# A change to a kernel

A Trainium2 kernel in raw Bass for eight cores. Each change is traced through the code before it is run; then its result is given, and at the end why.

## The inputs

The reference program's inputs, by name, type and shape, before any split over the cores:

~~~text
x: float32 [1, 16, 2048, 2048]
L0_conv_w: float32 [1, 16, 16]
L0_conv_qw1: float32 [1, 2048, 1, 2, 16]
L0_conv_qw2: float32 [1, 2048, 1, 2, 16]
L0_conv_kw1: float32 [1, 2048, 1, 2, 16]
L0_conv_kw2: float32 [1, 2048, 1, 2, 16]
L0_conv_qdd: float32 [1, 2048, 1, 16]
L0_conv_kdd: float32 [1, 2048, 1, 16]
L1_conv_qw1: float32 [1, 2048, 1, 2, 16]
L1_conv_qw2: float32 [1, 2048, 1, 2, 16]
L1_conv_kw1: float32 [1, 2048, 1, 2, 16]
L1_conv_kw2: float32 [1, 2048, 1, 2, 16]
L1_conv_qdd: float32 [1, 2048, 1, 16]
L1_conv_kdd: float32 [1, 2048, 1, 16]
L1_conv_w: float32 [1, 16, 16]
~~~

## The kernel

This version passes the check below.

~~~python
from contextlib import ExitStack
import concourse.bass as bass
from concourse import mybir
ALU = mybir.AluOpType
ACT = mybir.ActivationFunctionType
AX = mybir.AxisListType
F32 = mybir.dt.float32
P = 128
LAYERS = 2
RANK = 2
CORES = 8
TB = 128
SB = 2
MATS = TB
BATCHES = TB // MATS
PIECES = 1
SIDE = 128
PAIRS = SIDE // SB
GROUP = 8
GROUPS = SIDE // GROUP
GROUP_PAIRS = GROUP // SB
STEP = 32
STEP_GROUPS = STEP // GROUP
STEP_PAIRS = STEP // SB
ROUNDS = SIDE // STEP
SLOTS = 3
RINGS = 2
K_SLOTS = 8
FIRSTS = RANK + 1
DEPTHS = {"dve": 4, "pool": 3}
WARMUPS = 28
PARTS = 2
LAG = 3
AHEAD = 3
LENT = 59
PHASES = (("k", 0), ("q", 0), ("q", 1), ("k", 1))
def build(nc, x, base, q_factors, k_factors, out):
    STRIPS, HALVES = x.shape[:2]
    M = base.shape[2]
    FACTORS = FIRSTS + RANK * M
    E = P // M
    BLOCKS = STRIPS // PAIRS
    PIECE = SIDE // E
    PIECE_PAIRS = PIECE // SB
    TILES = [(h, bl) for h in range(HALVES) for bl in range(BLOCKS)]
    STEPS = [(tile, p, r) for tile in range(len(TILES)) for p in range(len(PHASES)) for r in range(ROUNDS)]
    K_STEPS = [step for step, (_, p, _) in enumerate(STEPS) if PHASES[p][0] == "k"]
    assert x.shape[2] == 1 and TB == SIDE and STEP == 2 * PIECE
    early, late = range(PIECE), range(PIECE, STEP)
    items = {
        "dve": [("first", early)] + [("piece", (layer, bl)) for layer, bl in ((0, 0), (1, 0), (0, 1), (1, 1))],
        "pool": [("first", late)] + [("rows", (h, layer, r, those)) for h in range(HALVES) for layer in range(LAYERS)
                                     for r in range(ROUNDS) for those in (early, late)],
    }
    def chunks_of(step):
        if step == 0:
            return [("dve", range(0, 1)), ("act", range(1, 2)), ("dve", range(2, 3)), ("act", range(3, 4))]
        tile, p, _ = STEPS[step - 1]
        if p % 2 == 0:
            return [("dve", range(0, 2)), ("dve", range(2, 4))]
        if tile < BLOCKS:
            return [("act", range(0, 3)), ("dve", range(3, 4))]
        return [("act", range(0, 2)), ("pool", range(2, 3)), ("dve", range(3, 4))]
    with ExitStack() as ctx:
        def sb(name, shape):
            return ctx.enter_context(nc.sbuf_tensor(name, shape, F32))
        def sem(name):
            return ctx.enter_context(nc.semaphore(name))
        tiles_sb = [sb(f"tile{h}", [P, PAIRS, SIDE, SB]) for h in range(2)]
        ring = sb("ring", [P, RINGS, STEP, M, E])
        q_table = sb("q_table", [P, LAYERS, ROUNDS, STEP, M])
        k_table = sb("k_table", [P, K_SLOTS, STEP, M])
        pieces = sb("pieces", [P, 2, PIECE, M])
        ident = sb("ident", [P, P])
        same_e = sb("same_e", [P, E])
        same_m = sb("same_m", [P, M])
        same_m_of_piece = sb("same_m_of_piece", [P, M])
        base_sb = sb("base_sb", [P, LAYERS, M])
        warm = sb("warm", [P, 1])
        late_factors = sb("dve_factors", [P, 2, PIECE, FACTORS])
        pool_factors = sb("pool_factors", [P, DEPTHS["pool"], PIECE, FACTORS])
        diags = {b: sb(f"{b}_diag", [P, PIECE, M]) for b in items}
        columns = nc.dram_tensor("columns", [LAYERS, BLOCKS, E, M, PIECE * M], F32).ap()
        prod = ctx.enter_context(nc.psum_tensor("prod", [P, SLOTS, GROUP, P], F32))
        mask = ctx.enter_context(nc.psum_tensor("mask", [P, E], F32))
        idle = ctx.enter_context(nc.psum_tensor("idle", [P, P], F32))
        lent = tiles_sb[1][:, LENT:, :, :].rearrange("p a t w -> p (a t w)")
        early_factors = [lent[:, i * PIECE * FACTORS:(i + 1) * PIECE * FACTORS].rearrange("p (r f) -> p r f", f=FACTORS)
                         for i in range(2)]
        factors = {"dve": early_factors + [late_factors[:, i, :, :] for i in range(2)],
                   "pool": [pool_factors[:, i, :, :] for i in range(DEPTHS["pool"])]}
        def factors_of(b, i):
            if b == "dve" and i == DEPTHS[b]:
                return 2
            return i % DEPTHS[b]
        base_loaded = sem("base_loaded")
        x_loaded = [sem(f"x_loaded{c}") for c in range(GROUPS)]
        stored = [sem(f"stored{c}") for c in range(GROUPS)]
        factors_loaded = {b: [sem(f"{b}_factors_loaded{i}") for i in range(DEPTHS[b])] for b in items}
        ident_zero = sem("ident_zero")
        ident_ready = sem("ident_ready")
        masks_ready = sem("masks_ready")
        base_ready = sem("base_ready")
        warmed = sem("warmed")
        multiplied_out = {b: sem(f"{b}_multiplied_out") for b in items}
        summed = {b: sem(f"{b}_summed") for b in items}
        built = {b: sem(f"{b}_built") for b in items}
        saved = [sem(f"saved{i}") for i in range(LAYERS * BLOCKS)]
        k_loaded = [sem(f"k_loaded{i}") for i in range(K_SLOTS)]
        filled = {b: [sem(f"{b}_filled{i}") for i in range(RINGS)] for b in ("dve", "act", "pool")}
        multiplied = sem("multiplied")
        act_evac = sem("act_evac")
        dve_evac = sem("dve_evac")
        part_multiplied = sem("part_multiplied")
        part_added = sem("part_added")
        def group(tile, p, b):
            return (tile * len(PHASES) + p) * GROUPS + b
        def evacuated(tile, p, b):
            return (act_evac, dve_evac)[p % 2], (tile * 2 + p // 2) * GROUPS + b + 1
        def filled_by(step, slot):
            b = next(b for b, slots in chunks_of(step) if slot in slots)
            before = sum(o == b for s in range(step % RINGS, step, RINGS) for o, _ in chunks_of(s))
            those = [slots for o, slots in chunks_of(step) if o == b]
            return filled[b][step % RINGS], before + next(i for i, slots in enumerate(those) if slot in slots) + 1
        def wait_spread(eng, step):
            for _, slots in chunks_of(step):
                eng.wait_ge(*filled_by(step, slots[0]))
        def built_by(b, kind, what):
            return built[b], items[b].index((kind, what)) + 1
        def k_slot(step):
            return K_STEPS.index(step) % K_SLOTS
        def k_loads(step):
            return K_STEPS.index(step) // K_SLOTS + (k_slot(step) > 0)
        def table_of(step):
            tile, p, r = STEPS[step]
            kind, layer = PHASES[p]
            return k_table[:, k_slot(step), :, :] if kind == "k" else q_table[:, layer, r, :, :]
        def factor_dmas(b, i):
            return E if items[b][i][0] == "piece" else 1
        def factors_there(b, i):
            those = [o for o in range(i + 1) if factors_of(b, o) == factors_of(b, i)]
            return factors_loaded[b][factors_of(b, i)], sum(factor_dmas(b, o) for o in those) * 16
        def make(eng, b, i):
            kind, what = items[b][i]
            count = PIECE
            sums = sum(2 if o == "rows" else 1 for o, _ in items[b][:i])
            diag, factor = diags[b][:, :, :], factors[b][factors_of(b, i)]
            first = factor[:, :, :RANK].rearrange("p r (f o) -> p r f o", o=1).broadcast_to([P, count, RANK, M])
            of_diag = factor[:, :, RANK:FIRSTS].broadcast_to([P, count, M])
            second = factor[:, :, FIRSTS:].rearrange("p r (f n) -> p r f n", f=RANK)
            same = same_m_of_piece if kind == "piece" else same_m
            if kind == "first":
                entries = k_table[:, 0, what.start:what.stop, :]
            elif kind == "piece":
                entries = pieces[:, i % 2, :, :]
            else:
                h, layer, r, those = what
                entries = q_table[:, layer, r, those.start:those.stop, :]
            eng.wait_ge(*factors_there(b, i))
            if i:
                eng.wait_ge(built[b], i)
            eng.tensor_tensor(diag, same[:, :].rearrange("p (o n) -> p o n", o=1).broadcast_to([P, count, M]),
                              of_diag, ALU.mult).then_inc(multiplied_out[b], 1)
            eng.tensor_tensor(second, second, first, ALU.mult).then_inc(multiplied_out[b], 1)
            if kind == "piece" and i > 2:
                eng.wait_ge(saved[i - 3], 16)
            if kind == "rows":
                eng.wait_ge(base_ready, 1)
                eng.wait_ge(multiplied_out[b], i * 2 + 1)
                eng.tensor_tensor(diag, diag, base_sb[:, layer, :].rearrange("p (o n) -> p o n", o=1).broadcast_to(
                    [P, count, M]), ALU.add).then_inc(summed[b], 1)
                sums += 1
                if h:
                    wait_spread(eng, STEPS.index((h * BLOCKS - 1, PHASES.index(("q", layer)), r)))
            eng.wait_ge(multiplied_out[b], i * 2 + 2)
            eng.tensor_tensor(entries, second[:, :, 0, :], second[:, :, 1, :], ALU.add).then_inc(summed[b], 1)
            eng.wait_ge(summed[b], sums + 1)
            eng.tensor_tensor(entries, entries, diag, ALU.add).then_inc(built[b], 1)
        def ready_to_spread(eng, step, slots):
            tile, p, r = STEPS[step]
            if step >= RINGS:
                before = STEPS[step - RINGS]
                eng.wait_ge(multiplied, group(*before[:2], before[2] * STEP_GROUPS + slots[-1]) + 1)
            if step == 0:
                eng.wait_ge(built["dve" if slots[-1] * GROUP < late.start else "pool"], 1)
            elif PHASES[p][0] == "k":
                eng.wait_ge(k_loaded[k_slot(step)], k_loads(step) * 32)
            else:
                those = early if slots[-1] * GROUP < late.start else late
                eng.wait_ge(*built_by("pool", "rows", (TILES[tile][0], PHASES[p][1], r, those)))
        def matrices(slots):
            return slice(slots.start * GROUP, slots.stop * GROUP)
        def spread_e(step, slots, e):
            return ring[:, step % RINGS, matrices(slots), :, e], table_of(step)[:, matrices(slots), :]
        def spread_all(step, slots, of_e):
            shape = [P, len(slots) * GROUP, M, E]
            return (ring[:, step % RINGS, matrices(slots), :, :],
                    table_of(step)[:, matrices(slots), :].rearrange("p j (n o) -> p j n o", o=1).broadcast_to(shape),
                    of_e[:, :].rearrange("p (a b e) -> p a b e", a=1, b=1).broadcast_to(shape), ALU.mult)
        def tile_of(tile, p, b):
            kind, layer = PHASES[p]
            buf = tiles_sb[(tile + 1 - layer) % 2]
            if kind == "k":
                return buf[:, b * GROUP_PAIRS:(b + 1) * GROUP_PAIRS, :, :]
            return buf[:, :, b * GROUP:(b + 1) * GROUP, :]
        def products(tile, p, b):
            v = prod[:, group(tile, p, b) % SLOTS, :, :]
            if PHASES[p][0] == "k":
                return v.rearrange("p (a w) t -> p a t w", w=SB)
            return v.rearrange("p t (a w) -> p a t w", w=SB)
        part_pairs = GROUP_PAIRS // PARTS
        def in_parts(tile, p, b):
            return group(tile, p, b) >= group(len(TILES), 0, 0) - SLOTS
        def parts_of(b):
            first = (b - (GROUPS - SLOTS)) * PARTS + 1
            return [(first + i, slice(i * part_pairs, (i + 1) * part_pairs)) for i in range(PARTS)]
        block = ctx.enter_context(nc.Block())
        def load_factors(eng, b, i):
            kind, what = items[b][i]
            before = [o for o in range(i) if factors_of(b, o) == factors_of(b, i)]
            if before:
                eng.wait_ge(built[b], before[-1] + 1)
            there, loaded = factors[b][factors_of(b, i)], factors_loaded[b][factors_of(b, i)]
            if kind == "rows":
                h, layer, r, those = what
                first = r * STEP + those.start
                eng.dma_start(there.rearrange("p r f -> p (r f)"),
                              q_factors[layer, h, 0][:, first * FACTORS:(first + PIECE) * FACTORS]
                              ).then_inc(loaded, 16)
            elif kind == "first":
                eng.dma_start(there.rearrange("p (a w) f -> p a (w f)", w=SB),
                              k_factors[0, what.start // SB:what.stop // SB, 0, :, :].rearrange("a p f -> p a f")
                              ).then_inc(loaded, 16)
            else:
                layer, bl = what
                for share in range(E):
                    first = bl * PAIRS + share * PIECE_PAIRS
                    some = k_factors[layer, first:first + PIECE_PAIRS, 0, :, :].rearrange("a (m e) f -> e m a f", e=E)
                    eng.dma_start(there[share * M:(share + 1) * M, :, :].rearrange("p (a w) f -> p a (w f)", w=SB),
                                  some[0]).then_inc(loaded, 16)
        @block.sync
        def _(sp):
            def strips(of, tile, those):
                h, bl = TILES[tile]
                first = bl * PAIRS
                return of[first + those.start:first + those.stop, h, 0, :, :, :].rearrange("a p t w -> p a t w")
            def load_x(tile, c):
                those = slice(c * GROUP_PAIRS, (c + 1) * GROUP_PAIRS)
                sp.dma_start(tiles_sb[tile % 2][:, those, :, :], strips(x, tile, those)).then_inc(x_loaded[c], 16)
            def store(tile, c):
                first = c * GROUP_PAIRS
                if not in_parts(tile, 3, c):
                    sp.wait_ge(*evacuated(tile, 3, c))
                    sp.dma_start(strips(out, tile, slice(first, first + GROUP_PAIRS)), tile_of(tile, 3, c)
                                 ).then_inc(stored[c], 16)
                    return
                for n, part in parts_of(c):
                    sp.wait_ge(part_added, n)
                    sp.dma_start(strips(out, tile, slice(first + part.start, first + part.stop)),
                                 tile_of(tile, 3, c)[:, part, :, :]).then_inc(stored[c], 16)
            def save(n):
                layer, bl = items["dve"][n + 1][1]
                sp.wait_ge(built["dve"], n + 2)
                sp.dma_start(columns[layer, bl].rearrange("e m f -> (e m) f"),
                             pieces[:, (n + 1) % 2, :, :].rearrange("p r n -> p (r n)")).then_inc(saved[n], 16)
            def load_columns(i):
                step = K_STEPS[i]
                tile, p, r = STEPS[step]
                what = PHASES[p][1], TILES[tile][1]
                if i >= K_SLOTS:
                    wait_spread(sp, K_STEPS[i - K_SLOTS])
                sp.wait_ge(saved[items["dve"].index(("piece", what)) - 1], 16)
                for half in range(STEP // PIECE):
                    some = columns[what[0], what[1], r * (STEP // PIECE) + half]
                    sp.dma_start(k_table[:, i % K_SLOTS, half * PIECE:(half + 1) * PIECE, :].rearrange("p r n -> p (r n)"),
                                 some.rearrange("m (o f) -> m o f", o=1).broadcast_to([M, E, PIECE * M])
                                 ).then_inc(k_loaded[i % K_SLOTS], 16)
            def load_first_x(c):
                if c >= AHEAD:
                    sp.wait_ge(x_loaded[c - AHEAD], 16)
                load_x(0, c)
            load_factors(sp, "dve", 0)
            load_first_x(0)
            load_factors(sp, "pool", 0)
            load_first_x(1)
            sp.dma_start(base_sb[:, :, :], base.rearrange("l p n -> p l n")).then_inc(base_loaded, 16)
            load_first_x(2)
            load_factors(sp, "pool", 1)
            load_first_x(3)
            save(0)
            load_first_x(4)
            load_columns(1)
            load_first_x(5)
            load_columns(2)
            load_factors(sp, "pool", 2)
            load_first_x(6)
            load_columns(3)
            load_first_x(7)
            for c in range(8, GROUPS):
                load_first_x(c)
                if c % 2:
                    load_factors(sp, "pool", (c + 1) // 2 - 2)
            load_factors(sp, "dve", 2)
            load_factors(sp, "dve", 3)
            for i in range(7, 1 + 2 * LAYERS * ROUNDS):
                load_factors(sp, "pool", i)
            save(1)
            for i in range(K_SLOTS // 2, K_SLOTS):
                load_columns(i)
            load_factors(sp, "dve", 4)
            save(2)
            save(3)
            for step, (tile, p, r) in enumerate(STEPS):
                if p in (1, 2):
                    i = (2 * tile + p) * ROUNDS + r
                    if K_SLOTS <= i < len(K_STEPS):
                        load_columns(i)
                if p in (1, 2) and tile % BLOCKS == BLOCKS - 1 and tile + 1 < len(TILES):
                    for half in range(2):
                        load_factors(sp, "pool", 1 + ((TILES[tile + 1][0] * LAYERS + p - 1) * ROUNDS + r) * 2 + half)
                if p == 3:
                    for c in range(r * STEP_GROUPS, (r + 1) * STEP_GROUPS):
                        if tile + 1 == len(TILES):
                            store(tile, c)
                            continue
                        sp.wait_ge(multiplied, group(tile, p, c) + 1)
                        load_x(tile + 1, c)
                        if c >= LAG:
                            store(tile, c - LAG)
                    if r == ROUNDS - 1 and tile + 1 < len(TILES):
                        for c in range(GROUPS - LAG, GROUPS):
                            store(tile, c)
            for c in range(GROUPS):
                sp.wait_ge(stored[c], (len(TILES) + (PARTS - 1) * in_parts(len(TILES) - 1, 3, c)) * 16)
        @block.gpsimd
        def _(pool):
            pool.memset(ident[:, :], 0.0).then_inc(ident_zero, 1)
            pool.wait_ge(ident_zero, 1)
            pool.affine_select(out=ident[:, :], in_=ident[:, :], compare_op=ALU.not_equal, fill=1.0,
                               base=0, pattern=[[-1, P]], channel_multiplier=1).then_inc(ident_ready, 1)
            pool.wait_ge(masks_ready, 4)
            for i in range(len(items["pool"])):
                make(pool, "pool", i)
            for step in range(1, len(STEPS)):
                for b, slots in chunks_of(step):
                    if b == "pool":
                        ready_to_spread(pool, step, slots)
                        pool.tensor_tensor(*spread_all(step, slots, same_e)).then_inc(filled["pool"][step % RINGS], 1)
        @block.vector
        def _(dve):
            def spread(step, at=None):
                for i, (b, slots) in enumerate(chunks_of(step)):
                    if b == "dve" and at in (None, i):
                        ready_to_spread(dve, step, slots)
                        dve.tensor_tensor(*spread_all(step, slots, mask)).then_inc(filled["dve"][step % RINGS], 1)
            def evacuate(tile, p, b):
                there = tile_of(tile, p, b)
                if in_parts(tile, p, b):
                    for n, part in parts_of(b):
                        dve.wait_ge(part_multiplied, n)
                        dve.tensor_tensor(there[:, part, :, :], products(tile, p, b)[:, part, :, :],
                                          there[:, part, :, :], ALU.add).then_inc(part_added, 1)
                    return
                dve.wait_ge(multiplied, group(tile, p, b) + 1)
                dve.tensor_tensor(there, products(tile, p, b), there, ALU.add).then_inc(dve_evac, 1)
            dve.wait_ge(ident_ready, 1)
            dve.tensor_reduce(same_m[:, :], ident[:, :].rearrange("p (m e) -> p m e", e=E), AX.X, ALU.add
                              ).then_inc(masks_ready, 1)
            dve.tensor_reduce(same_e[:, :], ident[:, :].rearrange("p (m e) -> p e m", e=E), AX.X, ALU.add
                              ).then_inc(masks_ready, 1)
            dve.tensor_reduce(mask[:, :], ident[:, :].rearrange("p (m e) -> p e m", e=E), AX.X, ALU.add
                              ).then_inc(masks_ready, 1)
            dve.tensor_reduce(same_m_of_piece[:, :], ident[:, :].rearrange("p (e m) -> p m e", e=E), AX.X, ALU.add
                              ).then_inc(masks_ready, 1)
            dve.wait_ge(masks_ready, 4)
            make(dve, "dve", 0)
            spread(0, at=0)
            make(dve, "dve", 1)
            spread(0, at=2)
            dve.wait_ge(base_loaded, 16)
            dve.tensor_tensor(base_sb[:, :, :], base_sb[:, :, :],
                              same_m[:, :].rearrange("p (o n) -> p o n", o=1).broadcast_to([P, LAYERS, M]),
                              ALU.add).then_inc(base_ready, 1)
            for step, (tile, p, r) in enumerate(STEPS):
                if p % 2 == 0:
                    spread(step + 1)
                    if (tile, p) == (0, 2) and r < LAYERS * BLOCKS - 1:
                        make(dve, "dve", r + 2)
                    continue
                if r == 0:
                    dve.wait_ge(*evacuated(tile, p - 1, GROUPS - 1))
                for s in range(STEP_GROUPS):
                    evacuate(tile, p, r * STEP_GROUPS + s)
                    if s == 1 and step + 1 < len(STEPS):
                        spread(step + 1)
        @block.scalar
        def _(act):
            def spread(step, at=None):
                for i, (b, slots) in enumerate(chunks_of(step)):
                    if b == "act" and at in (None, i):
                        ready_to_spread(act, step, slots)
                        for e in range(E):
                            dst, src = spread_e(step, slots, e)
                            last = act.activation(dst, src, ACT.Copy, scale=same_e[:, e:e + 1])
                        last.then_inc(filled["act"][step % RINGS], 1)
            def evacuate(tile, p, b):
                if p == 0 and tile:
                    act.wait_ge(stored[b], tile * 16)
                if group(tile, p, b) == LENT // GROUP_PAIRS:
                    act.wait_ge(built["dve"], 2)
                act.wait_ge(multiplied, group(tile, p, b) + 1)
                act.activation(tile_of(tile, p, b), products(tile, p, b), ACT.Copy).then_inc(act_evac, 1)
            load_factors(act, "dve", 1)
            act.wait_ge(masks_ready, 4)
            act.activation(warm[:, :], same_e[:, :1], ACT.Copy).then_inc(warmed, 1)
            act.wait_ge(warmed, 1)
            spread(0)
            for step, (tile, p, r) in enumerate(STEPS):
                if p % 2 == 0:
                    for s in range(STEP_GROUPS):
                        evacuate(tile, p, r * STEP_GROUPS + s)
                elif step + 1 < len(STEPS):
                    spread(step + 1)
        @block.tensor
        def _(pe):
            pe.wait_ge(ident_ready, 1)
            for j in range(WARMUPS):
                pe.matmul(idle[:, :], ident[:, :], ident[:, :], start=True, stop=True)
            for step, (tile, p, r) in enumerate(STEPS):
                kind, layer = PHASES[p]
                src = tiles_sb[(tile + layer) % 2]
                for s in range(STEP_GROUPS):
                    b = r * STEP_GROUPS + s
                    g = group(tile, p, b)
                    if s in [slots[0] for _, slots in chunks_of(step)]:
                        pe.wait_ge(*filled_by(step, s))
                    if g >= SLOTS:
                        pe.wait_ge(*evacuated(*divmod((g - SLOTS) // GROUPS, len(PHASES)), (g - SLOTS) % GROUPS))
                    if p == 0:
                        pe.wait_ge(x_loaded[b], tile * 16 + 16)
                    if p == 2:
                        pe.wait_ge(*evacuated(tile, 1, b))
                    for j in range(GROUP):
                        at = b * GROUP + j
                        cols = src[:, at // SB, :, at % SB] if kind == "k" else src[:, :, at, :]
                        last = pe.matmul(prod[:, g % SLOTS, j, :], ring[:, step % RINGS, s * GROUP + j, :, :].rearrange(
                            "p n e -> p (n e)"), cols, start=True, stop=True)
                        if in_parts(tile, p, b) and (j + 1) % (part_pairs * SB) == 0:
                            last.then_inc(part_multiplied, 1)
                    if not in_parts(tile, p, b):
                        last.then_inc(multiplied, 1)
def kernel(**inputs):
    import numpy as np
    import concourse.bacc as bacc
    from concourse.bass_utils import run_bass_kernel_spmd
    _, M, T, S = inputs["x"].shape
    E = P // M
    HALVES = T // E // TB
    STRIPS = S // CORES // SB
    arrays = [{} for _ in range(CORES)]
    nc = bacc.Bacc("TRN2", target_bir_lowering=False, num_devices=1)
    def dram(name, every):
        for core, a in enumerate(every):
            arrays[core][name] = a
        return nc.dram_tensor(name, every[0].shape, F32, kind="ExternalInput").ap()
    def layers(part):
        return np.stack([np.asarray(inputs[f"L{l}_conv_{part}"]) for l in range(LAYERS)]).squeeze()
    def own(a):
        return [np.ascontiguousarray(c) for c in a]
    xs = np.asarray(inputs["x"]).reshape(M, E, HALVES, BATCHES, MATS, CORES, STRIPS, SB)
    x = dram("x_tiles", own(xs.transpose(5, 6, 2, 3, 0, 1, 4, 7).reshape(CORES, STRIPS, HALVES, BATCHES, P, MATS, SB)))
    base = dram("base", [np.repeat(layers("w"), E, axis=1)] * CORES)
    def factors(kind):
        first = np.concatenate([layers(kind + "w1"), layers(kind + "dd")[:, :, None]], axis=2)
        second = layers(kind + "w2")
        first = first.transpose(3, 0, 1, 2)
        second = np.broadcast_to(second.reshape(1, *second.shape[:2], RANK * M), (*first.shape[:3], RANK * M))
        return np.concatenate([first, second], axis=3)
    q = factors("q").reshape(M, LAYERS, E, HALVES, PIECES, -1).transpose(1, 3, 4, 0, 2, 5)
    q_factors = dram("q_factors", [np.ascontiguousarray(q).reshape(LAYERS, HALVES, PIECES, P, -1)] * CORES)
    k = factors("k").reshape(M, LAYERS, CORES, STRIPS, PIECES, -1).transpose(2, 1, 3, 4, 0, 5)
    k_factors = dram("k_factors", own(np.repeat(k, E, axis=4)))
    out = nc.dram_tensor("out_tiles", x.shape, F32, kind="ExternalOutput").ap()
    build(nc, x, base, q_factors, k_factors, out)
    r = run_bass_kernel_spmd(nc, arrays, core_ids=list(range(CORES)))
    ys = np.stack([r.results[c]["out_tiles"] for c in range(CORES)])
    ys = ys.reshape(CORES, STRIPS, HALVES, BATCHES, M, E, MATS, SB).transpose(4, 5, 2, 3, 6, 0, 1, 7)
    return np.ascontiguousarray(ys).reshape(1, M, T, S)
~~~

## The check

Each version is built for the chip and then run in the instruction-level simulator with its race detector on. The run must end, and the outputs must be finite and agree with the reference within bounds. A version can fail by a data race, a semaphore race, a deadlock, NaN or inf, wrong values, a read of memory that it has not written, or a refusal by the build. The simulator fills memory that was never written with NaN and refuses most reads of bytes that still belong to an earlier tile. The race detector takes semaphore waits and drains, with what follows from them, as order. Queue order serves between TensorE's matmuls and transposes, except in the row-tile case below; on another engine it does not order a compute instruction's write after an earlier compute instruction's read, whatever the distance. It also counts as data races, when nothing orders them, two engines on one PSUM bank and 32-partition quadrant, reads included; two matmuls from different row tiles of one tiling mode into one bank and quadrant; and two Pool instructions in which different Q7 cores both read or both write the same 16 partitions, the cores being counted from each operand's start partition. A wait on an engine's compute instruction covers its earlier compute instructions. Most reads of SBUF or PSUM bytes last written under another tensor's name are refused, padding included.

## Change 1, to the kernel above

~~~diff
--- before.py
+++ after.py
@@ -27,12 +27,12 @@
 RINGS = 2
 K_SLOTS = 8
 FIRSTS = RANK + 1
-DEPTHS = {"dve": 4, "pool": 3}
-WARMUPS = 28
+DEPTHS = {"dve": 3, "pool": 3}
+WARMUPS = 20
 PARTS = 2
 LAG = 3
 AHEAD = 3
-LENT = 59
+LENT = 57
 PHASES = (("k", 0), ("q", 0), ("q", 1), ("k", 1))
 def build(nc, x, base, q_factors, k_factors, out):
     STRIPS, HALVES = x.shape[:2]
@@ -48,13 +48,14 @@
     assert x.shape[2] == 1 and TB == SIDE and STEP == 2 * PIECE
     early, late = range(PIECE), range(PIECE, STEP)
     items = {
-        "dve": [("first", early)] + [("piece", (layer, bl)) for layer, bl in ((0, 0), (1, 0), (0, 1), (1, 1))],
-        "pool": [("first", late)] + [("rows", (h, layer, r, those)) for h in range(HALVES) for layer in range(LAYERS)
-                                     for r in range(ROUNDS) for those in (early, late)],
+        "dve": [("piece", (layer, bl)) for layer, bl in ((0, 0), (1, 0), (0, 1), (1, 1))],
+        "pool": [("rows", (h, layer, r, those)) for h in range(HALVES) for layer in range(LAYERS)
+                 for r in range(ROUNDS) for those in (early, late)],
     }
+    SENT_STEPS = 2
     def chunks_of(step):
         if step == 0:
-            return [("dve", range(0, 1)), ("act", range(1, 2)), ("dve", range(2, 3)), ("act", range(3, 4))]
+            return [("dve", range(slot, slot + 1)) for slot in range(STEP_GROUPS)]
         tile, p, _ = STEPS[step - 1]
         if p % 2 == 0:
             return [("dve", range(0, 2)), ("dve", range(2, 4))]
@@ -83,16 +84,15 @@
         columns = nc.dram_tensor("columns", [LAYERS, BLOCKS, E, M, PIECE * M], F32).ap()
         prod = ctx.enter_context(nc.psum_tensor("prod", [P, SLOTS, GROUP, P], F32))
         mask = ctx.enter_context(nc.psum_tensor("mask", [P, E], F32))
-        idle = ctx.enter_context(nc.psum_tensor("idle", [P, P], F32))
+        idle = ctx.enter_context(nc.psum_tensor("idle", [P, STEP * M], F32))
         lent = tiles_sb[1][:, LENT:, :, :].rearrange("p a t w -> p (a t w)")
-        early_factors = [lent[:, i * PIECE * FACTORS:(i + 1) * PIECE * FACTORS].rearrange("p (r f) -> p r f", f=FACTORS)
-                         for i in range(2)]
-        factors = {"dve": early_factors + [late_factors[:, i, :, :] for i in range(2)],
+        to_all = lent[:, :E * P]
+        first_factors = lent[:, E * P:E * P + PIECE * FACTORS].rearrange("p (r f) -> p r f", f=FACTORS)
+        factors = {"dve": [first_factors] + [late_factors[:, i, :, :] for i in range(2)],
                    "pool": [pool_factors[:, i, :, :] for i in range(DEPTHS["pool"])]}
         def factors_of(b, i):
-            if b == "dve" and i == DEPTHS[b]:
-                return 2
-            return i % DEPTHS[b]
+            return 1 if b == "dve" and i == DEPTHS[b] else i % DEPTHS[b]
+        sent_to = [idle[:, :], prod[:, SLOTS - 1, :GROUP // 2, :].rearrange("p j t -> p (j t)")]
         base_loaded = sem("base_loaded")
         x_loaded = [sem(f"x_loaded{c}") for c in range(GROUPS)]
         stored = [sem(f"stored{c}") for c in range(GROUPS)]
@@ -102,6 +102,9 @@
         masks_ready = sem("masks_ready")
         base_ready = sem("base_ready")
         warmed = sem("warmed")
+        to_all_ready = sem("to_all_ready")
+        sent = sem("sent")
+        sent_copied = sem("sent_copied")
         multiplied_out = {b: sem(f"{b}_multiplied_out") for b in items}
         summed = {b: sem(f"{b}_summed") for b in items}
         built = {b: sem(f"{b}_built") for b in items}
@@ -130,10 +133,12 @@
         def k_slot(step):
             return K_STEPS.index(step) % K_SLOTS
         def k_loads(step):
-            return K_STEPS.index(step) // K_SLOTS + (k_slot(step) > 0)
+            return K_STEPS.index(step) // K_SLOTS + (k_slot(step) >= SENT_STEPS)
         def table_of(step):
             tile, p, r = STEPS[step]
             kind, layer = PHASES[p]
+            if step == 0:
+                return sent_to[0].rearrange("p (r n) -> p r n", n=M)
             return k_table[:, k_slot(step), :, :] if kind == "k" else q_table[:, layer, r, :, :]
         def factor_dmas(b, i):
             return E if items[b][i][0] == "piece" else 1
@@ -143,15 +148,13 @@
         def make(eng, b, i):
             kind, what = items[b][i]
             count = PIECE
-            sums = sum(2 if o == "rows" else 1 for o, _ in items[b][:i])
+            sums = i * (2 if kind == "rows" else 1)
             diag, factor = diags[b][:, :, :], factors[b][factors_of(b, i)]
             first = factor[:, :, :RANK].rearrange("p r (f o) -> p r f o", o=1).broadcast_to([P, count, RANK, M])
             of_diag = factor[:, :, RANK:FIRSTS].broadcast_to([P, count, M])
             second = factor[:, :, FIRSTS:].rearrange("p r (f n) -> p r f n", f=RANK)
             same = same_m_of_piece if kind == "piece" else same_m
-            if kind == "first":
-                entries = k_table[:, 0, what.start:what.stop, :]
-            elif kind == "piece":
+            if kind == "piece":
                 entries = pieces[:, i % 2, :, :]
             else:
                 h, layer, r, those = what
@@ -162,8 +165,9 @@
             eng.tensor_tensor(diag, same[:, :].rearrange("p (o n) -> p o n", o=1).broadcast_to([P, count, M]),
                               of_diag, ALU.mult).then_inc(multiplied_out[b], 1)
             eng.tensor_tensor(second, second, first, ALU.mult).then_inc(multiplied_out[b], 1)
-            if kind == "piece" and i > 2:
-                eng.wait_ge(saved[i - 3], 16)
+            if kind == "piece" and i >= 2:
+                eng.wait_ge(saved[i - 2], 16)
+                eng.wait_ge(sent, SENT_STEPS * 2)
             if kind == "rows":
                 eng.wait_ge(base_ready, 1)
                 eng.wait_ge(multiplied_out[b], i * 2 + 1)
@@ -182,7 +186,9 @@
                 before = STEPS[step - RINGS]
                 eng.wait_ge(multiplied, group(*before[:2], before[2] * STEP_GROUPS + slots[-1]) + 1)
             if step == 0:
-                eng.wait_ge(built["dve" if slots[-1] * GROUP < late.start else "pool"], 1)
+                eng.wait_ge(sent, slots[-1] * GROUP // PIECE + 1)
+            elif step < SENT_STEPS:
+                eng.wait_ge(sent_copied, step)
             elif PHASES[p][0] == "k":
                 eng.wait_ge(k_loaded[k_slot(step)], k_loads(step) * 32)
             else:
@@ -215,7 +221,7 @@
             first = (b - (GROUPS - SLOTS)) * PARTS + 1
             return [(first + i, slice(i * part_pairs, (i + 1) * part_pairs)) for i in range(PARTS)]
         block = ctx.enter_context(nc.Block())
-        def load_factors(eng, b, i):
+        def load_factors(eng, b, i, shares=range(E)):
             kind, what = items[b][i]
             before = [o for o in range(i) if factors_of(b, o) == factors_of(b, i)]
             if before:
@@ -227,13 +233,9 @@
                 eng.dma_start(there.rearrange("p r f -> p (r f)"),
                               q_factors[layer, h, 0][:, first * FACTORS:(first + PIECE) * FACTORS]
                               ).then_inc(loaded, 16)
-            elif kind == "first":
-                eng.dma_start(there.rearrange("p (a w) f -> p a (w f)", w=SB),
-                              k_factors[0, what.start // SB:what.stop // SB, 0, :, :].rearrange("a p f -> p a f")
-                              ).then_inc(loaded, 16)
             else:
                 layer, bl = what
-                for share in range(E):
+                for share in shares:
                     first = bl * PAIRS + share * PIECE_PAIRS
                     some = k_factors[layer, first:first + PIECE_PAIRS, 0, :, :].rearrange("a (m e) f -> e m a f", e=E)
                     eng.dma_start(there[share * M:(share + 1) * M, :, :].rearrange("p (a w) f -> p a (w f)", w=SB),
@@ -259,17 +261,17 @@
                     sp.dma_start(strips(out, tile, slice(first + part.start, first + part.stop)),
                                  tile_of(tile, 3, c)[:, part, :, :]).then_inc(stored[c], 16)
             def save(n):
-                layer, bl = items["dve"][n + 1][1]
-                sp.wait_ge(built["dve"], n + 2)
+                layer, bl = items["dve"][n][1]
+                sp.wait_ge(built["dve"], n + 1)
                 sp.dma_start(columns[layer, bl].rearrange("e m f -> (e m) f"),
-                             pieces[:, (n + 1) % 2, :, :].rearrange("p r n -> p (r n)")).then_inc(saved[n], 16)
+                             pieces[:, n % 2, :, :].rearrange("p r n -> p (r n)")).then_inc(saved[n], 16)
             def load_columns(i):
                 step = K_STEPS[i]
                 tile, p, r = STEPS[step]
                 what = PHASES[p][1], TILES[tile][1]
                 if i >= K_SLOTS:
                     wait_spread(sp, K_STEPS[i - K_SLOTS])
-                sp.wait_ge(saved[items["dve"].index(("piece", what)) - 1], 16)
+                sp.wait_ge(saved[items["dve"].index(("piece", what))], 16)
                 for half in range(STEP // PIECE):
                     some = columns[what[0], what[1], r * (STEP // PIECE) + half]
                     sp.dma_start(k_table[:, i % K_SLOTS, half * PIECE:(half + 1) * PIECE, :].rearrange("p r n -> p (r n)"),
@@ -279,35 +281,30 @@
                 if c >= AHEAD:
                     sp.wait_ge(x_loaded[c - AHEAD], 16)
                 load_x(0, c)
-            load_factors(sp, "dve", 0)
-            load_first_x(0)
+            load_factors(sp, "dve", 0, range(E // 2))
+            for c in range(3):
+                load_first_x(c)
             load_factors(sp, "pool", 0)
-            load_first_x(1)
             sp.dma_start(base_sb[:, :, :], base.rearrange("l p n -> p l n")).then_inc(base_loaded, 16)
-            load_first_x(2)
+            save(0)
+            load_first_x(3)
+            load_first_x(4)
+            load_columns(2)
+            load_first_x(5)
+            load_columns(3)
             load_factors(sp, "pool", 1)
-            load_first_x(3)
-            save(0)
-            load_first_x(4)
-            load_columns(1)
-            load_first_x(5)
-            load_columns(2)
-            load_factors(sp, "pool", 2)
-            load_first_x(6)
-            load_columns(3)
-            load_first_x(7)
-            for c in range(8, GROUPS):
+            for c in range(6, GROUPS):
                 load_first_x(c)
                 if c % 2:
-                    load_factors(sp, "pool", (c + 1) // 2 - 2)
+                    load_factors(sp, "pool", (c - 3) // 2)
+            load_factors(sp, "dve", 1)
             load_factors(sp, "dve", 2)
-            load_factors(sp, "dve", 3)
-            for i in range(7, 1 + 2 * LAYERS * ROUNDS):
+            for i in range(7, 2 * LAYERS * ROUNDS):
                 load_factors(sp, "pool", i)
             save(1)
             for i in range(K_SLOTS // 2, K_SLOTS):
                 load_columns(i)
-            load_factors(sp, "dve", 4)
+            load_factors(sp, "dve", 3)
             save(2)
             save(3)
             for step, (tile, p, r) in enumerate(STEPS):
@@ -317,7 +314,7 @@
                         load_columns(i)
                 if p in (1, 2) and tile % BLOCKS == BLOCKS - 1 and tile + 1 < len(TILES):
                     for half in range(2):
-                        load_factors(sp, "pool", 1 + ((TILES[tile + 1][0] * LAYERS + p - 1) * ROUNDS + r) * 2 + half)
+                        load_factors(sp, "pool", ((TILES[tile + 1][0] * LAYERS + p - 1) * ROUNDS + r) * 2 + half)
                 if p == 3:
                     for c in range(r * STEP_GROUPS, (r + 1) * STEP_GROUPS):
                         if tile + 1 == len(TILES):
@@ -348,11 +345,11 @@
                         pool.tensor_tensor(*spread_all(step, slots, same_e)).then_inc(filled["pool"][step % RINGS], 1)
         @block.vector
         def _(dve):
-            def spread(step, at=None):
-                for i, (b, slots) in enumerate(chunks_of(step)):
-                    if b == "dve" and at in (None, i):
+            def spread(step):
+                for b, slots in chunks_of(step):
+                    if b == "dve":
                         ready_to_spread(dve, step, slots)
-                        dve.tensor_tensor(*spread_all(step, slots, mask)).then_inc(filled["dve"][step % RINGS], 1)
+                        dve.tensor_tensor(*spread_all(step, slots, mask if step else same_e)).then_inc(filled["dve"][step % RINGS], 1)
             def evacuate(tile, p, b):
                 there = tile_of(tile, p, b)
                 if in_parts(tile, p, b):
@@ -373,10 +370,11 @@
             dve.tensor_reduce(same_m_of_piece[:, :], ident[:, :].rearrange("p (e m) -> p m e", e=E), AX.X, ALU.add
                               ).then_inc(masks_ready, 1)
             dve.wait_ge(masks_ready, 4)
+            dve.tensor_copy(to_all.rearrange("p (s e) -> p s e", e=E),
+                            ident[:, :].rearrange("p (s o) -> p s o", o=1).broadcast_to([P, P, E])
+                            ).then_inc(to_all_ready, 1)
             make(dve, "dve", 0)
-            spread(0, at=0)
-            make(dve, "dve", 1)
-            spread(0, at=2)
+            spread(0)
             dve.wait_ge(base_loaded, 16)
             dve.tensor_tensor(base_sb[:, :, :], base_sb[:, :, :],
                               same_m[:, :].rearrange("p (o n) -> p o n", o=1).broadcast_to([P, LAYERS, M]),
@@ -385,7 +383,7 @@
                 if p % 2 == 0:
                     spread(step + 1)
                     if (tile, p) == (0, 2) and r < LAYERS * BLOCKS - 1:
-                        make(dve, "dve", r + 2)
+                        make(dve, "dve", r + 1)
                     continue
                 if r == 0:
                     dve.wait_ge(*evacuated(tile, p - 1, GROUPS - 1))
@@ -395,9 +393,9 @@
                         spread(step + 1)
         @block.scalar
         def _(act):
-            def spread(step, at=None):
-                for i, (b, slots) in enumerate(chunks_of(step)):
-                    if b == "act" and at in (None, i):
+            def spread(step):
+                for b, slots in chunks_of(step):
+                    if b == "act":
                         ready_to_spread(act, step, slots)
                         for e in range(E):
                             dst, src = spread_e(step, slots, e)
@@ -407,14 +405,17 @@
                 if p == 0 and tile:
                     act.wait_ge(stored[b], tile * 16)
                 if group(tile, p, b) == LENT // GROUP_PAIRS:
-                    act.wait_ge(built["dve"], 2)
+                    act.wait_ge(built["dve"], 1)
+                    act.wait_ge(sent, SENT_STEPS * 2)
                 act.wait_ge(multiplied, group(tile, p, b) + 1)
                 act.activation(tile_of(tile, p, b), products(tile, p, b), ACT.Copy).then_inc(act_evac, 1)
-            load_factors(act, "dve", 1)
+            load_factors(act, "dve", 0, range(E // 2, E))
             act.wait_ge(masks_ready, 4)
             act.activation(warm[:, :], same_e[:, :1], ACT.Copy).then_inc(warmed, 1)
             act.wait_ge(warmed, 1)
-            spread(0)
+            act.wait_ge(sent, SENT_STEPS * 2)
+            act.activation(k_table[:, 1, :, :].rearrange("p r n -> p (r n)"), sent_to[1], ACT.Copy
+                           ).then_inc(sent_copied, 1)
             for step, (tile, p, r) in enumerate(STEPS):
                 if p % 2 == 0:
                     for s in range(STEP_GROUPS):
@@ -425,7 +426,17 @@
         def _(pe):
             pe.wait_ge(ident_ready, 1)
             for j in range(WARMUPS):
-                pe.matmul(idle[:, :], ident[:, :], ident[:, :], start=True, stop=True)
+                pe.matmul(idle[:, :P], ident[:, :], ident[:, :], start=True, stop=True)
+            def send(step):
+                if step == 0:
+                    pe.wait_ge(to_all_ready, 1)
+                    pe.wait_ge(*built_by("dve", "piece", (0, 0)))
+                for half in range(2):
+                    share = step * 2 + half
+                    pe.matmul(sent_to[step][:, half * PIECE * M:(half + 1) * PIECE * M],
+                              to_all[:, share * P:(share + 1) * P], pieces[:, 0, :, :].rearrange("p r n -> p (r n)"),
+                              start=True, stop=True).then_inc(sent, 1)
+            send(0)
             for step, (tile, p, r) in enumerate(STEPS):
                 kind, layer = PHASES[p]
                 src = tiles_sb[(tile + layer) % 2]
@@ -440,6 +451,10 @@
                         pe.wait_ge(x_loaded[b], tile * 16 + 16)
                     if p == 2:
                         pe.wait_ge(*evacuated(tile, 1, b))
+                    if g == 1:
+                        send(1)
+                    if g == SLOTS - 1:
+                        pe.wait_ge(sent_copied, 1)
                     for j in range(GROUP):
                         at = b * GROUP + j
                         cols = src[:, at // SB, :, at % SB] if kind == "k" else src[:, :, at, :]
~~~

### Trace

**Step 1. Hunks in order.**
- Constants: dve depth becomes 3, WARMUPS 20, LENT 57.
- `items` loses both "first" entries. `SENT_STEPS = 2` is new, and step 0 becomes four dve chunks.
- `idle` grows to [P, STEP * M]. `lent` now holds `to_all` and `first_factors`, `sent_to` names two PSUM areas, and `factors_of` changes.
- Semaphores `to_all_ready`, `sent` and `sent_copied` are added.
- `k_loads`, `table_of`, `make` and `ready_to_spread` are re-indexed.
- `load_factors` gains `shares`. The sync stream is reordered and `save`/`load_columns` are shifted by one.
- DVE copies `ident` into `to_all`, makes piece 0 and spreads step 0 from PSUM. ACT copies `sent_to[1]` to `k_table` slot 1. PE gains `send(0)`, `send(1)` and a wait at g == 2.

**Step 2. Sizes.** `STEP == 2 * PIECE` gives PIECE = 16, E = 8, M = 16, FACTORS = 3 + 32 = 35. `lent` starts at pair 57, so it has 7 × 256 = 1792 floats. `to_all` takes 1024 and `first_factors` 560, ending at 1584, so they fit and are disjoint. SBUF does not grow.

**Step 3. PSUM placement.** `prod` is 3 × 8 × 128 × 4 = 12288 bytes, or six banks. `mask` is 32 bytes and `idle` is now 512 × 4 = 2048 bytes, one whole bank. Could `idle` straddle two banks by starting right after `mask`? In the passing kernel the warmup matmuls write `idle` while DVE reduces into `mask`, both after only `ident_ready`. Had these shared a bank, the check would have reported a conflict. So `mask` and `idle` start in separate banks: six + one + one = eight. `sent_to[1]` is `prod[:, 2, :4, :]`, exactly bank 4.

**Step 4. Does the sent data have the right rows?** `to_all[p, s*8+e] = ident[p, s]`. For share k, column j is 1 where p = 16k + j//8. The output row j is therefore `pieces` row 16k + m, with m = j//8. The column DMA of `columns[..., r*2+half]` broadcast over E gives the same layout. Each send has 256 output columns, 1 KiB, within one bank, and the contraction covers all 128 written partitions of `pieces`.

**Step 5. Loading the factors.** Sync sends shares 0..3 and ACT shares 4..7, each adding 16 to `dve_factors_loaded0`. `factors_there("dve", 0)` waits for 8 × 16 = 128, the full total, so no partial count can meet it. Items 1 and 2 use the two late buffers. Item 3 reuses index 1 after `built["dve"]` reaches 2, and its wait is 256.

**Step 6. Operand rules of the step 0 spread.** `table_of(0)` is PSUM and the other input is `mask if step else same_e`, which is SBUF for step 0. That is one PSUM input and an SBUF output, as the Trainium skill's PSUM page allows for VectorE.

**Step 7. Order around `idle`.** The writer is:

`pe.matmul(sent_to[step][:, half * PIECE * M:(half + 1) * PIECE * M], ... ).then_inc(sent, 1)`

In `send(0)`, half 0 writes idle columns 0..255 and raises `sent` to 1. Half 1 writes columns 256..511 and raises it to 2. Between them PE waits for nothing.

The reader is DVE's `spread(0)`, with `eng.wait_ge(sent, slots[-1] * GROUP // PIECE + 1)`:
- slot 0: 0 // 16 + 1 = 1
- slot 1: 8 // 16 + 1 = 1
- slot 2: 16 // 16 + 1 = 2
- slot 3: 24 // 16 + 1 = 2

Is the slot 0 read ordered against half 1's matmul? It reads idle columns 0..127 and waits only for half 0. Half 1 follows in PE's queue with no wait on `filled` or any DVE semaphore. The bytes differ, but step 3 puts all 512 columns in one bank, and both matmuls write all four quadrants, since 128 output partitions are covered. The Trainium skill's PSUM page says a TensorE write and a VectorE read on one bank × quadrant at once raise `PSUM_COLLISION` even at disjoint columns, so guarding must be by bank. Nothing orders this pair: slot 0's wait does not cover half 1, and half 1 does not wait for slot 0. Slot 1's read has the same hole. Slots 2 and 3 are covered by `sent` ≥ 2.

**Step 8. Could another wait close it?** Before slot 0 DVE passes `make(dve, "dve", 0)`, whose increments PE waits on through `built_by("dve", "piece", (0, 0))`. That orders `make` before both sends, not half 1 before the read. `step >= RINGS` is false for step 0. The pair stays open.

**Step 9. `send(1)` and bank 4.** PE issues it before group 1's matmuls, when slot 2 of `prod` is unused. ACT waits for `sent` ≥ 4, copies, and increments `sent_copied`. PE waits for that before g == 2. Both halves precede the only reader, so this area is ordered.

**Step 10. Deadlock.** PE reaches g == 1 after the fills of slots 0 and 1, which need only `sent` 1. ACT then gets `sent` 4. DVE's `spread(1)` needs `sent_copied` 1, which needs no DVE step 1 work. No cycle appears. Pool item 0 needs `base_ready`, which DVE gives after `spread(0)`. Pool item 3's factors wait for `built["pool"]` 1, which is reachable.

**Step 11. Lent area and tables.** Groups covering pairs 56..59 are evacuated at group 57 // 4 = 14, after `built["dve"]` 1 and `sent` 4, so factors and `to_all` are finished with. `make` of item 2 rewrites `pieces` 0 after `saved[0]` and `sent` 4. K loads: slots 0 and 1 first receive a DMA at indices 8 and 9, where `k_loads` gives 1; slot 2 gives 1, then 2. These counts agree.

**Step 12. Weighing.** The build should accept the kernel, and values and semaphore counts trace correctly. The open place is the read of `idle` by DVE after `sent` ≥ 1, beside PE's second send into the same bank and quadrants. It has no order on any schedule and comes before the first real matmul group. The forecast is a data race as a PSUM bank conflict.

Verdict before the run: it fails with a data race (chance of passing: 4 in 100).

### Result

The version failed with a data race.

~~~text
PsumBankConflict: PSUM bank conflict (core 0): DVE READ(idle) and the earlier PE WRITE(idle) both use PSUM bank 7, partitions 0-31, and nothing orders them: the earlier instruction is PE instruction #22 and engine DVE is only synchronized with PE instructions through #21.
Prior Instruction I-2265 :  PE Matmult out=[dt.float32@idle_set+256:[[512, 128], [1, 256]]] in=[dt.float32@pieces_set:[[512, 128], [1, 256]], dt.float32@tile1_set+14720:[[16384, 128], [1, 128]]] start_tensor_calc=True stop_tensor_calc=True tile_size=(128, 128) tile_position=(0, 0)  update:S[sent]++1
Current Instruction I-1022 : DVE TensorTensor wait:S[sent]>=1 out=[dt.float32@ring_set:[[8192, 128], [1, 1024]]] in=[dt.float32@idle_set:[[512, 128], [1, 128], [0, 8]], dt.float32@same_e_set:[[8, 128], [0, 8], [0, 16], [1, 8]]] op=AluOpType.mult  update:S[dve_filled0]++1
~~~

## Trying a fix

Step 7 of the trace found this fault. I-1022 is the slot 0 spread on `sent` >= 1. I-2265, PE #22, is half 1's matmul, writing `idle` from column 256 in the same bank 7, while DVE is ordered only through #21, half 0. All step 0 spreads must wait for both halves.

~~~diff
--- before.py
+++ after.py
@@ -187,5 +187,5 @@
                 eng.wait_ge(multiplied, group(*before[:2], before[2] * STEP_GROUPS + slots[-1]) + 1)
             if step == 0:
-                eng.wait_ge(sent, slots[-1] * GROUP // PIECE + 1)
+                eng.wait_ge(sent, STEP // PIECE)
             elif step < SENT_STEPS:
                 eng.wait_ge(sent_copied, step)
~~~

Every step 0 read of `idle` now follows both matmuls of `send(0)`, and no later matmul writes that bank. PE issues both halves without waiting for a fill, so count 2 is reachable and no deadlock arises. The later increments of `sent` follow the two counted ones on PE. `send(1)` uses bank 4, whose reader already waits for all four. The remaining risk is a second fault hidden in the re-indexed loads or the lent area. Chance of passing: 88 in 100.

The patched version passed the check.

The pass confirms step 7: with `eng.wait_ge(sent, STEP // PIECE)` the conflict is gone and no second fault shows in this check; the patched version was not run on a chip. The patch cures the fault. It gives up the overlap of the slot 0 and 1 spreads with half 1's matmul. "All step 0 spreads must wait" is too strong: slots 2 and 3 already did, and PE could instead wait for `filled_by(0, 1)` before half 1.

## Why change 1 failed

The rule that decides is the check's: a TensorE write and a VectorE read on one PSUM bank and quadrant need an order even where the bytes differ. A chip could be harmed too: the PSUM page measured `PSUM_COLLISION` and wrong reads when such accesses overlap, disjoint columns included (this kernel on a chip: not run). The passing kernel never read `idle`; its step 0 spread read `k_table` in SBUF.

The trace in hindsight. The forecast of the trace was right, and step 7 decided it. Step 3 inferred the placement of `mask`, `idle` and `prod` from the passing kernel, since the allocator is not printed; the message confirms the bank of `idle` only. The first run did not test steps 9 to 11. The patched version's pass bears out their outcome: bank 4 is ordered, no deadlock arises, and the lent area and the table loads give right values. In step 10 the fills of slots 0 and 1 now need `sent` 2, which changes nothing there, since PE sends both halves before group 0.

To carry over. When a change splits a PSUM result into parts that are announced one by one to another engine, check that the parts not yet announced lie in a different bank or quadrant from the part being read, or that the reader waits for them too, or that their writer waits for the read; disjoint columns are not enough.
